# A change to a kernel

A Trainium2 kernel in raw Bass. Each change is traced through the code before it is run; then its result is given, and at the end why.

## The inputs

From the reference program:

~~~python
kernel_name = 'mk_flamingo_gated_d2_seqx_r4_47b527'
~~~

The reference program's inputs, by name, type and shape:

~~~text
x: float32 [16, 128, 512]
ctx_2048: float32 [16, 128, 512]
mask_BxS2_bk0: bool [16, 128]
g_xattn: float32 [2]
g_ffn: float32 [2]
L0_xattn_norm_w: float32 [512]
L0_xattn_wq: float32 [512, 512]
L0_xattn_wk: float32 [512, 512]
L0_xattn_wv: float32 [512, 512]
L0_xattn_wo: float32 [512, 512]
L0_xattn_wg: float32 [512, 512]
L0_ffn_weight: float32 [512, 512]
L0_ffn_bias: float32 [512]
L1_ffn_gate_w: float32 [16, 512]
L1_ffn_expert_bias: float32 [16]
L1_ffn_w1: float32 [16, 512, 352]
L1_ffn_w2: float32 [16, 352, 512]
L1_ffn_w3: float32 [16, 512, 352]
L1_ffn_sw1: float32 [512, 704]
L1_ffn_sw2: float32 [704, 512]
L1_ffn_sw3: float32 [512, 704]
~~~

## The kernel

This version passes the check below. Parts that the changes do not touch are left out, as marked.

~~~python
from contextlib import ExitStack
import concourse.bass as bass
from concourse import mybir
ALU = mybir.AluOpType
ACT = mybir.ActivationFunctionType
AX = mybir.AxisListType
F32 = mybir.dt.float32
F32R = mybir.dt.float32r
BF16 = mybir.dt.bfloat16
U8 = mybir.dt.uint8
U32 = mybir.dt.uint32
I32 = mybir.dt.int32
P = 128
NB, S, D = 16, 128, 512
KC = D // P
GB = 4
NG = NB // GB
GT = GB * S
NH, HD = 16, 32
HQ = P // HD
# ... lines 21 to 24 left out
E, I, TOPK = 16, 352, 4
EG, TOPG = 4, 2
T_ALL = NB * S
NT = T_ALL * TOPK // P + E
PADS = P
NSH = 2
UT = 4
TRIPS = NT // UT
SCALE_STEPS = 11
IC = [P, P, I - 2 * P]
RAW = 2 * KC * I + 3 * D
# ... lines 36 to 41 stand in the diff
    return pe.matmul(out, lhs(1), rhs(0), start=False, stop=last)
def program(nc, x, ctx_in, mask, g_x, g_f, norm_w, wq, wk, wv, wo, wg, fw, fb,
            gate_w, ebias, w1, w2, w3, sw1, sw2, sw3, out):
    with ExitStack() as top:
        def sb(name, shape, dt=F32):
            return top.enter_context(nc.sbuf_tensor(name, shape, dt))
        X = sb("X", [P, NB, D])
        bst = sb("bst", [P, NB, 6])
        mean = sb("mean", [P, NB])
        rstd = sb("rstd", [P, NB])
        tmp16 = sb("tmp16", [P, 7, NB])
        nhalf = sb("nhalf", [P, NB])
        identF = sb("identF", [P, P])
        identB = sb("identB", [P, P], BF16)
        onesF = sb("onesF", [P, P])
        onesB = sb("onesB", [P, P], BF16)
# ... lines 58 to 63 stand in the diff
            parts[f"passed_{e}"] = top.enter_context(nc.semaphore(f"passed_{e}"))
        attention_and_ternary(nc, parts, x, g_x, g_f, fw, fb, ctx_in, mask, norm_w, wq, wk, wv, wo, wg, sw1, sw2, sw3)
        experts(nc, parts, gate_w, ebias, w1, w2, w3, sw1, sw2, sw3, out)
def row_scale(dve, c, done, tiles, eps):
    t, bst, mean = c["tmp16"][:, :, tiles], c["bst"][:, tiles, :], c["mean"][:, tiles]
# ... lines 69 to 83 left out
def shift(dve, c, tiles):
    mean = c["mean"][:, tiles]
    return dve.scalar_tensor_tensor(out=mean, in0=mean, scalar=-1.0, in1=c["rstd"][:, tiles], op0=ALU.mult, op1=ALU.mult)
def row_power(pool, c, done, tiles, powered):
    pool.wait_ge(done, 7)
    pool.tensor_tensor(c["rstd"][:, tiles], c["tmp16"][:, 4, tiles], c["nhalf"][:, tiles], ALU.pow).then_inc(powered, 1)
def attention_and_ternary(nc, c, x, g_x, g_f, fw, fb, ctx_in, mask, norm_w, wq, wk, wv, wo, wg, sw1, sw2, sw3):
    X, identF = c["X"], c["identF"]
    with ExitStack() as st:
        def sb(name, shape, dt=F32):
            return st.enter_context(nc.sbuf_tensor(name, shape, dt))
        def sem(name):
# ... lines 96 to 102 stand in the diff
        mrow = sb("mrow", [P, GB, S], BF16)
        mask_g = sb("mask_g", [P, GB, S], U8)
        CT = sb("CT", [P, 2, D])
        xn = sb("xn", [P, 2, D])
        with ExitStack() as shortly:
            sraw = shortly.enter_context(nc.sbuf_tensor("shared_raw", [P, P + RAW], F32))
        xT = sb("xT", [P, 2, 2, KC, 2 * S], F32R)
# ... lines 110 to 115 stand in the diff
        pT = sb("pT", [P, 2, HQ, S])
# ... lines 117 to 125 left out
        uT = sb("fuT", [P, D], BF16)
# ... lines 127 to 129 left out
        mask_u8 = sb("mask_u8", [NB, S], U8)
        gates = sb("gates", [1, 4])
# ... lines 132 to 136 left out
        aCX = [CT[:, n, :] for n in range(2)] + [qT[:, 0, :, :].rearrange("p k t -> p (k t)")[:, n * D:(n + 1) * D] for n in range(2)]
# ... lines 138 to 140 left out
        T, M, SC = bank("T", 2), bank("M", 2), bank("SC", 2)
        O, REC = bank("O", 1)[0], bank("REC", 1)[0]
        mask_f = dg[0:NB, :]
# ... lines 144 to 151 left out
        NU, NH2 = NB * HQ, 2 * NB
        TILED = ("xT", "cT", "v", "g", "rc", "bc", "on", "oT", "oP", "st", "sf", "sx", "nm", "mk", "u", "uT", "fm")
# ... lines 154 to 160 stand in the diff
                nums = [int(n) if n.lstrip("-").isdigit() else n for n in nums]
                if kind in TILED:
                    nums[0] += GB * g
                    if not 0 <= nums[0] < NB:
                        continue
                elif kind in ("q", "k"):
                    nums[0] += 2 * g
                    if nums[0] >= NB // 2:
                        continue
                elif kind in ("Sa", "Sb", "pv"):
                    nums[0] += 2 * GB * g
                    if nums[0] >= NH2:
                        continue
                elif kind in ("sm", "pT"):
                    nums[0] += NQ * g
                    if nums[0] >= NU:
                        continue
                elif kind in ("ra", "rb", "rd"):
                    nums[0] += 2 * g
                    if not 0 <= nums[0] < NB // 2:
                        continue
                    nums[0] += FIRST
                elif kind in ("xa", "xb", "xd"):
                    kind = "r" + kind[1]
# ... lines 185 to 192 stand in the diff
        for g in range(NG):
            d = during.get(g, ("",) * 10)
# ... lines 195 to 206 left out
        plan += steps(
# ... lines 208 to 213 left out
            "bc.2 pv.5 on.2 oT.2 st.1 pT.12 v.3 Sa.7 pT.13 Sb.7 sm.14 sm.15 ra.0 "
            "oP.2 rb.0 pv.6 pT.14 rc.3 aS.0.0 pT.15 aT.0 rd.0 bc.3 pv.7 on.3 oT.3 u.0 aS.0.1 ag.0.0 aT.1 aS.0.2 ag.0.1 "
# ... lines 216 to 222 stand in the diff
            text = [between.get(m, "")]
# ... lines 224 to 233 left out
                text += [f"qh.{b + 2} ks.{b + 2}"]
# ... lines 235 to 243 stand in the diff
        order = {}
        for kinds in ((k,) for k in {s[0] for s in plan}):
# ... lines 246 to 248 left out
        def at(kinds, s):
            return order[kinds].get(s, 0)
        def up_to(kinds, sub, n):
            return len([s for s in list(order[kinds])[:max(n, 0)] if s[0] in sub])
        def wait(eng, sem_, n):
            if n > 0:
                eng.wait_ge(sem_, n)
        w_in = {n: sem(f"w_in_{n}") for n in ORDER}
        g_in, nw_in, mask_in, mg_in, b_in, c_in, f_in = (sem(n) for n in (
            "g_in", "nw_in", "mask_in", "mg_in", "b_in", "c_in", "f_in"))
        x_in = [sem(f"x_in{q}") for q in range(NG)]
        zeroed, consts, gates_bc, tg_ready, hg_ready, b_ready = (sem(n) for n in (
            "zeroed", "consts", "gates_bc", "tg_ready", "hg_ready", "b_ready"))
        m_ready, m_tr, m_col = sem("m_ready"), sem("m_tr"), sem("m_col")
        w_tr, w_hi, w_lo = sem("w_tr"), sem("w_hi"), sem("w_lo")
        seen, scales, powered, x_norm, mrow_ready = (sem(n) for n in ("seen", "scales", "powered", "x_norm", "mrow_ready"))
        t_fill, t_hi, t_lo, m_fill, m_act, m_dve = (sem(n) for n in ("t_fill", "t_hi", "t_lo", "m_fill", "m_act", "m_dve"))
        s_half, s_fill, s_out, p_exp, pv = (sem(n) for n in ("s_half", "s_fill", "s_out", "p_exp", "pv"))
        o_norm, r_out, o_hi, o_lo = (sem(n) for n in ("o_norm", "r_out", "o_hi", "o_lo"))
        added, biased, q_step, f_step, some_ok = (sem(n) for n in ("added", "biased", "q_step", "f_step", "some_ok"))
# ... lines 269 to 274 stand in the diff
            return (j // 2 * 2 + r % 2) * HQ + r // 2 * 2 + j % 2
# ... lines 276 to 281 left out
        def projected(eng, n, t):
            eng.wait_ge(m_fill, at(M_KINDS, (n, t, KC - 1) if n in "qk" else (n, t)))
        with nc.Block() as block:
            @block.sync
            def _(sp):
# ... lines 287 to 289 left out
                def load_w(n):
                    for o_ in range(KC):
                        sp.dma_start(raw[n][o_], dram[n][o_ * P:(o_ + 1) * P, :]).then_inc(w_in[n], 16)
                def load_ctx(p):
                    sp.dma_start(CT[:, :, :], ctx_in[2 * p:2 * p + 2].rearrange("b p d -> p b d")).then_inc(c_in, 16)
                def load_masks(g):
                    sp.dma_start(mask_g[:, :, :], mask[g * GB:(g + 1) * GB].rearrange("(a b) m -> a b m", a=1)
# ... lines 297 to 309 stand in the diff
                load_masks(0)
                load_w("g")
                load_w("o")
                load_fw(0)
                sp.dma_start(brow[:, :], fb.rearrange("(a n) -> a n", a=1).to_broadcast([P, D])).then_inc(b_in, 16)
# ... lines 315 to 317 left out
                for s in plan:
                    if s[0] == "cx":
                        b = s[1]
                        if b < 2:
                            sp.wait_ge(t_fill, at(T_KINDS, ("cT", NB - 2 + b)))
                        elif b < GB:
                            sp.wait_ge(s_fill, 4 * (NB - 2))
                        else:
# ... lines 326 to 331 stand in the diff
                        projected(sp, "k", NB // 2 - 1)
# ... lines 333 to 347 left out
            def _(pool):
# ... lines 349 to 360 left out
                pool.tensor_scalar(hg[:, :], c["tg"][:, 0:1], 0.5, None, ALU.mult).then_inc(hg_ready, 1)
# ... lines 362 to 366 left out
                for s in plan:
# ... lines 368 to 375 left out
                        pool.tensor_tensor(c["rstd"][:, tiles], c["tmp16"][:, 4, tiles], c["nhalf"][:, tiles], ALU.pow)\
# ... lines 377 to 391 left out
                        pool.tensor_scalar(brow[:, :], brow[:, :], c["tg"][:, 2:3], None, ALU.mult).then_inc(b_ready, 1)
# ... lines 393 to 399 left out
                    elif kind == "fm":
                        pool.wait_ge(m_dve, at(BY_DVE, s))
                        pool.wait_ge(biased, t + 1)
                        pool.tensor_tensor(X[:, t, :], X[:, t, :], upd[:, :], ALU.add).then_inc(added, 1)
            @block.tensor
            def _(pe):
                def weight(n):
# ... lines 407 to 416 stand in the diff
                            i = pe.transpose(RING[f % len(RING)][:, oc * P:(oc + 1) * P], raw[n][oc][:, kc * P:(kc + 1) * P],
                                             identF[:, :])
                        i.then_inc(w_tr, 1)
                def transposes(s, tf):
                    kind, t, bk = s[0], s[1], T[(tf - 1) % 2]
                    if kind == "ft":
                        for k in range(KC):
# ... lines 424 to 430 stand in the diff
                    i.then_inc(t_fill, 1)
                def project(s, mf):
# ... lines 433 to 443 left out
                    else:
                        w = W["o" if kind == "oP" else kind]
                        cols = slice(t % 2 * S, t % 2 * S + S)
                        for k in range(KC):
                            lhs = {"v": lambda h: cT[:, t // 2 % 2, h, k, cols], "g": lambda h: xT[:, t // 2 % 2, h, k, cols],
                                   "oP": lambda h: oT[:, h, k, :]}[kind]
# ... lines 450 to 469 stand in the diff
                            pe.wait_ge(c_in, 16 * (t // 2 + 1))
# ... lines 471 to 503 left out
                    elif kind in M_KINDS:
# ... lines 505 to 510 stand in the diff
                            pe.wait_ge(t_lo, at(SPLIT, ("xT" if kind == "q" else "cT", 2 * t + 1)))
                        elif kind == "v":
                            pe.wait_ge(w_lo, KC * (ORDER.index("v") + 1))
                            pe.wait_ge(t_lo, at(SPLIT, ("cT", t)))
# ... lines 515 to 563 left out
                    elif kind == "bc":
# ... lines 565 to 571 left out
                                              start=True, stop=True)
# ... lines 573 to 586 stand in the diff
                                .then_inc(w_hi, 1)
                    elif kind in T_KINDS:
                        tf = at(T_KINDS, s)
                        src = T[(tf - 1) % 2][:, :]
                        act.wait_ge(t_fill, tf)
                        if kind == "aT":
                            if t < 2:
                                projected(act, "v", NB - 1)
# ... lines 595 to 600 stand in the diff
                            dst = (xT if kind == "xT" else cT)[:, t // 2 % 2, 0, :, t % 2 * S:(t % 2 + 1) * S]
                            act.activation(dst, src.rearrange("p (k t) -> p k t", k=KC), ACT.Copy).then_inc(t_hi, 1)
                        elif kind == "pT":
                            wait(act, pv, at(PV, ("pv", t // 2 - 1)))
                            act.activation(pT[:, t % 2, :, :].rearrange("p j m -> p (j m)"), src, ACT.Copy).then_inc(t_hi, 1)
# ... lines 606 to 614 left out
                    elif kind in BY_ACT:
# ... lines 616 to 618 left out
                        if kind == "g":
                            wait(act, m_dve, at(BY_DVE, ("oP", t - 2)))
                            act.activation(gs[:, t % 2, :], src, ACT.Tanh, scale=0.5).then_inc(m_act, 1)
# ... lines 622 to 624 left out
                        else:
# ... lines 626 to 631 stand in the diff
                            act.wait_ge(t_fill, at(T_KINDS, ("xT", NB - 2 + t)))
                        else:
                            act.wait_ge(aq_lo, t - 1)
                        act.activation(axn[:, t % 2, :], X[:, t, :], ACT.Identity, scale=c["rstd"][:, t:t + 1],
                                       bias=c["mean"][:, t:t + 1]).then_inc(a_norm, 1)
# ... lines 637 to 671 left out
            def _(dve):
# ... lines 673 to 679 left out
                    mean, diff, squares, var, r1 = c["mean"][:, tiles], t[:, 0, :], t[:, 1, :], t[:, 2, :], t[:, 3, :]
# ... lines 681 to 698 left out
                    scale_step(i, 11, dve.tensor_tensor(c["rstd"][:, scaled[i]], t[:, 3, :], t[:, 5, :], ALU.mult))
# ... lines 700 to 720 left out
                    step(1, dve.tensor_scalar(u[:, :], X[:, t, :], c["mean"][:, t:t + 1], c["rstd"][:, t:t + 1],
                                              ALU.subtract, ALU.mult))
# ... lines 723 to 728 left out
                def ternary(o_):
# ... lines 730 to 740 left out
                    wait(dve, t_fill, at(T_KINDS, ("ft", o_ - 1)))
# ... lines 742 to 758 stand in the diff
                                                     in1=W[t][:, 0, kc, :].bitcast(F32), op0=ALU.mult,
                                                     op1=ALU.subtract).then_inc(w_lo, 1)
                    elif kind == "tc":
                        dve.wait_ge(a_powered, t + 1)
                        shift(dve, c, fresh[t]).then_inc(a_shift, 1)
# ... lines 764 to 774 left out
                    elif kind == "aO":
# ... lines 776 to 778 left out
                        dve.scalar_tensor_tensor(out=X[:, t, :], in0=M[(mf - 1) % 2][:, :], scalar=c["tg"][:, 1:2], in1=X[:, t, :],
                                                 op0=ALU.mult, op1=ALU.add).then_inc(m_dve, 1)
                        dve.wait_ge(m_dve, at(BY_DVE, s))
                        dve.bn_stats(c["bst"][:, t, :], X[:, t, :]).then_inc(a_seen, 1)
                    elif kind == "aT":
                        tf = at(T_KINDS, s)
# ... lines 785 to 790 stand in the diff
                        a = xT if kind == "xT" else cT
                        hi_, lo_ = (a[:, t // 2 % 2, h, :, t % 2 * S:(t % 2 + 1) * S] for h in range(2))
                        dve.tensor_tensor(lo_, T[(tf - 1) % 2][:, :].rearrange("p (k t) -> p k t", k=KC), hi_.bitcast(F32),
                                          ALU.subtract).then_inc(t_lo, 1)
# ... lines 795 to 810 left out
                        dve.tensor_scalar(xn[:, t % 2, :], X[:, t, :], c["mean"][:, t:t + 1], c["rstd"][:, t:t + 1],
                                          ALU.subtract, ALU.mult).then_inc(x_norm, 1)
# ... lines 813 to 854 left out
                    elif kind == "on":
                        dve.wait_ge(pv, at(PV, ("pv", 2 * t + 1)))
                        dve.wait_ge(r_out, t + 1)
                        dve.tensor_tensor(o[:, :], O[:, :], o[:, :], ALU.mult).then_inc(o_norm, 1)
                    elif kind == "oT":
                        hi_, lo_ = (oT[:, h, :, :].rearrange("p k t -> p (k t)") for h in range(2))
# ... lines 861 to 867 stand in the diff
        m = dict(meta=sb("m_meta", [1, META], I32),
                 pos=sb("m_pos", [P, NB, 8]), vals=sb("m_vals", [P, NB, TOPK, 3]), rows_d=rows_d, out_rows=out.rearrange("b p d -> (b p) d"),
                 stored=st.enter_context(nc.semaphore("stored")),
                 first=sb("m_first", [P, 2, D]), g_in=[st.enter_context(nc.semaphore(f"g_in{b}")) for b in range(UT)],
# ... lines 872 to 898 left out
def routing_and_shared_expert(nc, c, m, gate_w, ebias, w1, w2, w3, sw1, sw2, sw3):
    X = c["X"]
    with ExitStack() as st:
        def sb(name, shape, dt=F32):
            return st.enter_context(nc.sbuf_tensor(name, shape, dt))
        def sem(name):
            return st.enter_context(nc.semaphore(name))
        def bank(name, n):
            return [st.enter_context(nc.psum_tensor(f"{name}{i}", [P, 512], F32)) for i in range(n)]
        XT = sb("XT", [P, NG, 2, KC, GT], F32R)
        r13, r2 = raw13(m, slice(0, 1)), raw2(m, slice(0, 1))
        r1, r3 = r13[:, :, 0, :], r13[:, :, 1, :]
        W1, W3, W2 = [m["W13"][:, :, :, 0, :]], [m["W13"][:, :, :, 1, :]], [m["W2"][:, :, :, :]]
        sl = m["first"]
        h = sb("eh", [P, 1, D])
        hT = sb("ehT", [P, 2, 3, GT], F32R)
        A, B, Y = bank("eA", 2), bank("eB", 2), bank("eY", 2)
        T = Y
        L, CP = bank("eL", 1)[0], bank("eC", 1)[0]
# ... lines 918 to 920 left out
        gwT = sb("egwT", [P, KC, 2, E], F32R)
# ... lines 922 to 941 left out
        tri, bias = sb("r_tri", [P, EG, EG]), sb("r_bias", [P, E])
# ... lines 943 to 950 left out
        NX = 4
        with ExitStack() as shortly:
            before_w1, before_w3, before_w2 = (shortly.enter_context(nc.sbuf_tensor(f"before_{n}", [P, w], F32))[:, :]
                                               for n, w in (("w1", 2 * KC * I), ("w3", 2 * KC * I), ("w2", 6 * D)))
# ... lines 955 to 961 stand in the diff
            early[:, n * NB * E:(n + 1) * NB * E].rearrange("p (t e) -> p t e", t=NB) for n in range(6))
        early = early[:, 6 * NB * E:]
# ... lines 964 to 968 left out
        early = before_w2
# ... lines 970 to 974 left out
        (g_in, scales, powered, tri_ok, gt, g_hi, g_lo, bias_ps, normed, t_fill, t_hi, t_lo, logits, sig, routed,
         iotas, counted, sel_ok, meta_ok, pads_in) = (
            sem(f"e_{n}") for n in ("g_in", "scales", "powered", "tri", "gt", "g_hi", "g_lo", "bias_ps", "normed",
                                    "t_fill", "t_hi", "t_lo", "logits", "sig", "routed", "iotas", "counted", "sel_ok",
# ... lines 979 to 985 stand in the diff
        spare_ok, spot_set, spare_ps = (sem(f"e_{n}") for n in ("spare_ok", "spot_set", "spare_ps"))
        tab_a_set, tab_b_set, tab_used = (sem(f"e_{n}") for n in ("tab_a_set", "tab_b_set", "tab_used"))
        NU = NSH * NG
        ab_fill, a_out, b_out, h_hi, h_lo, y_fill, y_out = (sem(f"e{n}") for n in (
# ... lines 990 to 997 stand in the diff
        def part(b, n):
# ... lines 999 to 1002 left out
        def wait(eng, s_, n):
            if n > 0:
                eng.wait_ge(s_, n)
        with nc.Block() as block:
            @block.sync
            def _(sp):
                def load_second():
# ... lines 1010 to 1013 left out
                    sp.dma_start(r2[:, 0:2, :], sw2[b * I:b * I + 2 * P, :].rearrange("(k p) i -> p k i", p=P)).then_inc(w2_in, 16)
# ... lines 1015 to 1022 stand in the diff
                load_second()
# ... lines 1024 to 1090 left out
            def _(pe):
                def gate():
                    pe.wait_ge(g_in, 32)
                    for k in range(KC):
                        i = pe.transpose(G[:, k * E:(k + 1) * E], gw[:, k * P:(k + 1) * P], c["identF"][0:E, 0:E])
# ... lines 1096 to 1102 stand in the diff
                    else:
                        pe.wait_ge(lg_out, g)
                    for k in range(KC):
                        pe.matmul(L[0:2 * E, :], gwT[:, k, :, :].rearrange("p h e -> p (h e)"), XT[:, g, 0, k, :],
                                  start=k == 0, stop=False)
                        i = pe.matmul(L[0:E, :], gwT[:, k, 0, :], XT[:, g, 1, k, :], start=False, stop=k == KC - 1)
                    i.then_inc(lg_fill, 1)
                def logit_rows(g):
                    pe.wait_ge(lg_out, g + 1)
                    for t in range(g * GB, (g + 1) * GB):
                        i = pe.matmul(LR[:, t * E:(t + 1) * E], lgT[:, t % GB * P:(t % GB + 1) * P], fold, start=True, stop=True)
                    i.then_inc(logits, 1)
                def hidden(q, halves=(0, 1)):
                    u, ch = q // 3, q % 3
                    b, gr = u // NG, u % NG
# ... lines 1118 to 1124 stand in the diff
                        for k in range(KC):
                            x_ = mm3(pe, bk[0:IC[ch], :], lambda j: W_[:, j, k, cols],
                                     lambda j: XT[:, gr, j, k, :], k == 0, k == KC - 1)
                    if 1 in halves:
                        x_.then_inc(ab_fill, 1)
                def outer(u):
                    b = u // NG
# ... lines 1132 to 1181 left out
                def tile_experts():
                    pe.wait_ge(meta_ok, 2)
                    pe.transpose(CP[0:E + 1, 2 * P:3 * P], hot, c["identF"][:, :]).then_inc(meta_ps, 1)
                def counts():
                    pe.wait_ge(sel_ok, 1)
                    pe.wait_ge(tri_ok, 4)
# ... lines 1188 to 1205 stand in the diff
                        logit_rows(t // GB - 1)
# ... lines 1207 to 1225 left out
            def _(act):
                def split_hi(b, n):
                    raw, hi, _ = part(b, n)
                    if b:
                        act.wait_ge(w13_in if n < 2 else w2_in, 32)
                    else:
                        act.wait_ge(c["sw13_in"] if n < 2 else c["sw2_in"], 32)
                    act.activation(hi, raw, ACT.Copy).then_inc(w_hi, 1)
# ... lines 1234 to 1237 left out
                def gated(q):
# ... lines 1239 to 1244 left out
                    act.activation(hT[0:n, 0, q % 3, :], h[0:n, 0, :], ACT.Copy).then_inc(h_hi, 1)
                def norm(t):
# ... lines 1247 to 1270 stand in the diff
                        logits_out(t // GB - 1)
# ... lines 1272 to 1274 left out
                act.wait_ge(logits, NG)
# ... lines 1276 to 1294 left out
            def _(dve):
# ... lines 1296 to 1354 left out
                    step(dve.tensor_scalar(total[:, 1, :], total[:, 1, :], c["tg"][:, 3:4], None, ALU.mult))
# ... lines 1356 to 1485 left out
                def gated(q):
# ... lines 1487 to 1489 left out
                    dve.tensor_tensor(h[0:n, 0, :], B[q % 2][0:n, :], sl[0:n, q % 2, :], ALU.mult).then_inc(b_out, 1)
# ... lines 1491 to 1514 stand in the diff
                        gated(t // GB - 1)
# ... lines 1516 to 1555 left out
                        dve.scalar_tensor_tensor(out=X[:, tt, :], in0=Y[n % 2][:, :], scalar=c["tg"][:, 3:4],
                                                 in1=X[:, tt, :], op0=ALU.mult, op1=ALU.add).then_inc(y_out, 1)
def expert_tiles(nc, c, m, w1, w2, w3):
    identF = c["identF"]
    with ExitStack() as st:
        def sb(name, shape, dt=F32):
            return st.enter_context(nc.sbuf_tensor(name, shape, dt))
        def sem(name):
            return st.enter_context(nc.semaphore(name))
        def bank(name, n):
            return [st.enter_context(nc.psum_tensor(f"{name}{i}", [P, 512], F32)) for i in range(n)]
# ... lines 1567 to 1572 left out
        xT = sb("t_xT", [P, 2, 2, KC, P], F32R)
# ... lines 1574 to 1584 left out
        g_in = m["g_in"]
# ... lines 1586 to 1819 left out
~~~

## The check

Each version is built for the chip and then run in the instruction-level simulator with its race detector on. The run must end, and the outputs must be finite and agree with the reference within bounds. A version can fail by a data race, a semaphore race, a deadlock, NaN or inf, wrong values, a read of memory that it has not written, or a refusal by the build. The simulator fills memory that was never written with NaN and refuses most reads of bytes that still belong to an earlier tile.

## Change 1, to the kernel above

~~~diff
--- before.py
+++ after.py
@@ -36,6 +36,7 @@
 AT_FIRST, AT_NEXT, AT_PLACE, AT_USE = 0, NT + 1, 2 * NT + 1, 3 * NT + 2
 AT_ONE, AT_TWO, AT_TRIPS = AT_USE + TRIPS, AT_USE + TRIPS + 1, AT_USE + TRIPS + 2
 META = AT_TRIPS + 1
+EARLY, XT_PAD, ROWS_PAD = 2, 2560, 432
 def mm3(pe, out, lhs, rhs, first, last):
     pe.matmul(out, lhs(0), rhs(0), start=first, stop=False)
     pe.matmul(out, lhs(0), rhs(1), start=False, stop=False)
@@ -58,6 +59,8 @@
         tg = sb("tg", [P, 4])
         parts = dict(X=X, bst=bst, mean=mean, rstd=rstd, tmp16=tmp16, identF=identF, identB=identB, onesF=onesF,
                      onesB=onesB, nhalf=nhalf, tg=tg)
+        parts["rows_d"] = nc.dram_tensor("rows_d", [T_ALL + PADS, D], F32, kind="Internal").ap()
+        parts["row_out"] = [top.enter_context(nc.semaphore(f"row_out{b}")) for b in range(GB)]
         for n in ("sw13_in", "sw2_in"):
             parts[n] = top.enter_context(nc.semaphore(n))
         for e in ("pool", "sp", "dve", "act"):
@@ -96,7 +99,11 @@
             return st.enter_context(nc.semaphore(name))
         def bank(name, n):
             return [st.enter_context(nc.psum_tensor(f"{name}{i}", [P, 512], F32)) for i in range(n)]
-        W = {n: sb(f"W{n}", [P, 2, KC, D], F32R) for n in "kqvgo"}
+        W = {n: sb(f"W{n}", [P, 2, KC, D], F32R) for n in "kqv"}
+        with ExitStack() as shortly:
+            xt0 = shortly.enter_context(nc.sbuf_tensor("columns_first", [P, XT_PAD + 2 * KC * GT], F32R))[:, XT_PAD:]
+        XT0 = xt0.rearrange("p (h k t) -> p h k t", h=2, k=KC)
+        W.update({n: sb(f"W{n}", [P, 2, KC, D], F32R) for n in "go"})
         nw = sb("nw", [P, KC])
         hg = sb("hg", [P, 1])
         mcol = sb("mcol", [P, NB])
@@ -110,6 +117,9 @@
         cT = sb("cT", [P, 2, 2, KC, 2 * S], F32R)
         qT = sb("qT", [P, 2, KC, 2 * S])
         kT = sb("kT", [P, 2, KC, 2 * S])
+        with ExitStack() as shortly:
+            rows = shortly.enter_context(nc.sbuf_tensor("rows_first", [P, ROWS_PAD + GB * D], F32))[:, ROWS_PAD:]
+        rows = c["rows"] = rows.rearrange("p (b d) -> p b d", b=GB)
         va = sb("va", [P, NH, HD])
         gs = sb("gs", [P, 2, D])
         pr = sb("pr", [P, 2, HQ, S])
@@ -154,7 +164,7 @@
         def steps(text, g):
             out = []
             for word in text.split():
-                if word == "sw":
+                if word in ("sw", "gt", "mf"):
                     out.append((word, 0))
                     continue
                 kind, *nums = word.split(".")
@@ -185,8 +195,9 @@
                 out.append((kind, *nums))
             return out
         NQ, FIRST = GB * HQ, 3
-        start = ("W.k cT.0 cT.1 W.q sx.0 sx.1 sx.2 sx.3 xa.0 k.0.0 k.0.1 W.v xb.0 k.0.2 k.0.3 xd.0 nm.0 nm.1 W.g xT.0 xT.1 "
-                 "mk.0 mk.1 mk.2 mk.3 q.0.0 q.0.1 nm.2 nm.3 W.o q.0.2 q.0.3 ")
+        start = ("W.k Wh.k Wl.k mf cT.0 cT.1 gt W.q Wh.q Wl.q sx.0 sx.1 sx.2 sx.3 xa.0 k.0.0 k.0.1 W.v Wh.v Wl.v.0.1 xb.0 Wl.v.2.3 "
+                 "k.0.2 k.0.3 xd.0 nm.0 nm.1 W.g Wh.g.0.1.2 Wl.g.0 xT.0 xT.1 Wh.g.3 Wl.g.1.2.3 mk.0 mk.1 mk.2 mk.3 q.0.0 q.0.1 nm.2 nm.3 "
+                 "W.o Wh.o Wl.o q.0.2 q.0.3 ")
         during = {0: ("sx.4 sx.5 sx.6 sx.7", "xa.1", "fq.0 xb.1", "xd.1", "ft.0 fq.1 fg.0", "ft.1 fq.2 fg.1",
                       "sx.8 sx.9 ft.2 sx.10 sx.11 fg.2", "fq.3 sx.12 sx.13 sx.14 sx.15 xa.2", "ft.3 xb.2 fg.3", "xd.2")}
         plan = steps(start, 0)
@@ -216,7 +227,8 @@
             "oP.3 uT.0 u.1 fm.0 ", NG - 1)
         between = {2: "uT.-3", 3: "sf.-4", 4: "fm.-3 st.-2", 6: "st.-1", 8: "ra.-1 sf.-3", 10: "rb.-1", 12: "rd.-1 u.-2", 17: "uT.-2",
                    18: "u.-1", 20: "fm.-2", 23: "uT.-1", 25: "sf.-2", 26: "fm.-1", 28: "sw", 30: "sf.-1", 32: "ta.1", 34: "tb.1", 36: "tc.1",
-                   44: "ta.2", 48: "tb.2", 50: "tc.2", 52: "ta.3", 56: "tb.3", 58: "tc.3"}
+                   44: "ta.2", 48: "tb.2", 50: "tc.2", 52: "ta.3", 54: "rn.0", 56: "tb.3 rn.1", 58: "tc.3", 60: "rT.0",
+                   62: "rT.1"}
         MS = NB * KC
         for m in range(MS):
             b, n = m // KC, m % KC
@@ -235,9 +247,10 @@
             if n == KC - 1 and b + GB < NB:
                 text += [f"cx.{b + GB}"]
             plan += steps(" ".join(text), NG)
+        plan += steps("rn.2 rn.3", NG)
         fresh = [slice(0, 3 * GB), slice(3 * GB, NB), slice(0, 2 * GB), slice(2 * GB, 3 * GB)]
         scaled = [slice(0, GB), slice(GB, 2 * GB), slice(2 * GB, NB)] + [slice(2 * p, 2 * p + 2) for p in range(NB // 2)]
-        SPLIT, T_KINDS = ("xT", "cT", "aT"), ("xT", "cT", "aT", "pT", "uT", "ft")
+        SPLIT, T_KINDS = ("xT", "cT", "aT", "rT"), ("xT", "cT", "aT", "rT", "pT", "uT", "ft")
         BY_ACT, BY_DVE = ("q", "k", "g", "fg"), ("v", "oP", "fm", "aO")
         M_KINDS, X_UPD, STATS = BY_ACT + BY_DVE, ("oP", "fm"), ("sx", "st", "sf")
         PV = ("pv", "bc")
@@ -269,6 +282,7 @@
         ac_in = [sem(f"ac_in{n}") for n in range(GB)]
         a_norm, aq_hi, ak_hi, aq_lo, as_fill, as_hi, as_lo, as_used, a_scales, a_powered, a_seen, a_shift = (sem(n) for n in (
             "a_norm", "aq_hi", "ak_hi", "aq_lo", "as_fill", "as_hi", "as_lo", "as_used", "a_scales", "a_powered", "a_seen", "a_shift"))
+        row_ready = sem("row_ready")
         U_STEPS, F_STEPS, A_STEPS = 6, 8, 7
         RING = SC + [O, REC]
         def col_of(j, r):
@@ -297,13 +311,13 @@
                                  .to_broadcast([P, GB, S])).then_inc(mg_in, 16)
                 def load_fw(o_):
                     sp.dma_start(u[:, :], fw[o_ * P:(o_ + 1) * P, :]).then_inc(f_in, 16)
+                load_w("k")
+                sp.dma_start(mask_u8[:, :], mask).then_inc(mask_in, 16)
                 sp.dma_start(gates[:, 0:2], g_x.rearrange("(a n) -> a n", a=1)).then_inc(g_in, 16)
                 sp.dma_start(gates[:, 2:4], g_f.rearrange("(a n) -> a n", a=1)).then_inc(g_in, 16)
-                load_w("k")
+                load_ctx(0)
                 with nc.allow_non_contiguous_dma(reason="512 scales once"):
                     sp.dma_start(nw[:, :], norm_w.rearrange("(k p) -> p k", p=P)).then_inc(nw_in, 16)
-                sp.dma_start(mask_u8[:, :], mask).then_inc(mask_in, 16)
-                load_ctx(0)
                 load_w("q")
                 load_x(0)
                 load_w("v")
@@ -326,6 +340,9 @@
                             sp.wait_ge(t_fill, at(T_KINDS, ("aT", b - GB)))
                             sp.wait_ge(aq_lo, b - GB + 1)
                         sp.dma_start(aCX[b % GB], ctx_in[b]).then_inc(ac_in[b % GB], 16)
+                    elif s[0] == "rn":
+                        sp.wait_ge(row_ready, s[1] + 1)
+                        sp.dma_start(c["rows_d"][s[1] * P:(s[1] + 1) * P, :], rows[:, s[1], :]).then_inc(c["row_out"][s[1]], 16)
                     elif s[0] == "sw":
                         projected(sp, "g", NB - 1)
                         projected(sp, "v", NB - 1)
@@ -407,10 +424,6 @@
                     pe.wait_ge(w_in[n], 16 * KC)
                     for kc in range(KC):
                         f = KC * ORDER.index(n) + kc
-                        if f == 0:
-                            pe.wait_ge(tg_ready, 1)
-                        if f == 1:
-                            pe.wait_ge(m_col, 1)
                         wait(pe, w_hi, f - len(RING) + 1)
                         wait(pe, w_lo, f - len(RING) + 1)
                         for oc in range(KC):
@@ -424,7 +437,7 @@
                             i = pe.transpose(bk[:, :].bitcast(BF16)[:, k * P:(k + 1) * P], uT[:, k * P:(k + 1) * P],
                                              c["identB"][:, :])
                     else:
-                        src = {"aT": lambda k: aCX[t % GB][:, k * P:(k + 1) * P], "xT": lambda k: xn[:, t % 2, k * P:(k + 1) * P], "cT": lambda k: CT[:, t % 2, k * P:(k + 1) * P],
+                        src = {"rT": lambda k: rows[:, t, k * P:(k + 1) * P], "aT": lambda k: aCX[t % GB][:, k * P:(k + 1) * P], "xT": lambda k: xn[:, t % 2, k * P:(k + 1) * P], "cT": lambda k: CT[:, t % 2, k * P:(k + 1) * P],
                                "pT": lambda k: pr[:, t % 2, k, :], "uT": lambda k: u[:, k * P:(k + 1) * P]}[kind]
                         for k in range(KC):
                             i = pe.transpose(bk[:, k * P:(k + 1) * P], src(k), identF[:, :])
@@ -450,20 +463,23 @@
                             i = mm3(pe, bk[:, :], lhs, lambda h: w[:, h, k, :], k == 0, k == KC - 1)
                     i.then_inc(m_fill, 1)
                 pe.wait_ge(consts, 3)
-                pe.wait_ge(g_in, 32)
-                pe.matmul(SC[0][:, 0:4], c["onesF"][0:1, :], gates[0:1, :], start=True, stop=True).then_inc(gates_bc, 1)
-                pe.wait_ge(m_ready, 1)
-                pe.transpose(SC[1][:, 0:NB], mask_f, identF[0:NB, 0:NB]).then_inc(m_tr, 1)
                 for s in plan:
                     kind, t = s[0], s[1]
                     if kind == "W":
                         weight(t)
+                    elif kind == "gt":
+                        pe.wait_ge(g_in, 32)
+                        pe.matmul(M[0][:, 0:4], c["onesF"][0:1, :], gates[0:1, :], start=True, stop=True).then_inc(gates_bc, 1)
+                        pe.wait_ge(m_ready, 1)
+                        pe.transpose(M[1][:, 0:NB], mask_f, identF[0:NB, 0:NB]).then_inc(m_tr, 1)
                     elif kind in T_KINDS:
                         tf = at(T_KINDS, s)
                         wait(pe, t_hi, tf - 2)
                         wait(pe, t_lo, up_to(T_KINDS, SPLIT, tf - 2))
                         if kind == "xT":
                             pe.wait_ge(x_norm, t + 1)
+                        elif kind == "rT":
+                            pe.wait_ge(row_ready, t + 1)
                         elif kind == "aT":
                             pe.wait_ge(ac_in[t % GB], 16 * (t // GB + 1))
                         elif kind == "cT":
@@ -505,6 +521,10 @@
                         mf = at(M_KINDS, s)
                         wait(pe, m_act, up_to(M_KINDS, BY_ACT, mf - 2))
                         wait(pe, m_dve, up_to(M_KINDS, BY_DVE, mf - 2))
+                        if mf == 1:
+                            pe.wait_ge(tg_ready, 1)
+                        if mf == 2:
+                            pe.wait_ge(m_col, 1)
                         if kind in ("q", "k"):
                             n = ORDER.index(kind)
                             pe.wait_ge(w_lo, KC * (n + 1))
@@ -573,14 +593,17 @@
                         i.then_inc(pv, 1)
             @block.scalar
             def _(act):
-                act.wait_ge(gates_bc, 1)
-                act.activation(c["tg"][:, :], SC[0][:, 0:4], ACT.Tanh).then_inc(tg_ready, 1)
-                act.wait_ge(nw_in, 16)
-                act.wait_ge(hg_ready, 1)
                 for s in plan:
                     kind, t = s[0], s[1]
-                    if kind == "W":
-                        for kc in range(KC):
+                    if kind == "gt":
+                        act.wait_ge(gates_bc, 1)
+                        act.activation(c["tg"][:, :], M[0][:, 0:4], ACT.Tanh).then_inc(tg_ready, 1)
+                    elif kind == "Wh":
+                        if t == "q":
+                            act.wait_ge(nw_in, 16)
+                        if t == "o":
+                            act.wait_ge(hg_ready, 1)
+                        for kc in s[2:] or range(KC):
                             f = KC * ORDER.index(t) + kc
                             act.wait_ge(w_tr, f + 1)
                             act.activation(W[t][:, 0, kc, :], RING[f % len(RING)][:, :], ACT.Copy, scale=scale_of(t, kc))\
@@ -595,6 +618,11 @@
                             else:
                                 summed(act, KC * (t - 2) + KC - 1)
                             act.activation(avT[:, t % 2, 0, :], src, ACT.Copy).then_inc(t_hi, 1)
+                        elif kind == "rT":
+                            projected(act, "g", NB - 1)
+                            projected(act, "oP", NB - 1)
+                            act.activation(XT0[:, 0, :, t * P:(t + 1) * P], src.rearrange("p (k n) -> p k n", k=KC), ACT.Copy)\
+                                .then_inc(t_hi, 1)
                         elif kind in SPLIT:
                             wait(act, m_fill, max(at(M_KINDS, (n, b)) for n in "gv" for b in (t // 2 * 2 - 4, t // 2 * 2 - 3)))
                             wait(act, m_fill, max(at(M_KINDS, (n, t // 2 - 2, KC - 1)) for n in "qk"))
@@ -626,6 +654,13 @@
                             wait(act, s_out, 8 * (2 * t - 2))
                             act.activation((qT if kind == "q" else kT)[:, t % 2, s[2], :], src[:, 0:2 * S], ACT.Copy)\
                                 .then_inc(m_act, 1)
+                    elif kind == "rn":
+                        act.wait_ge(a_shift, 3)
+                        act.wait_ge(m_dve, at(BY_DVE, ("oP", NB - 1)))
+                        act.wait_ge(t_fill, at(T_KINDS, ("pT", NU - 1)))
+                        act.wait_ge(pv, at(PV, ("pv", NH2 - 1)))
+                        act.activation(rows[:, t, :], X[:, t, :], ACT.Identity, scale=c["rstd"][:, t:t + 1],
+                                       bias=c["mean"][:, t:t + 1]).then_inc(row_ready, 1)
                     elif kind == "an":
                         act.wait_ge(a_shift, 1 if t < fresh[0].stop else 2)
                         if t < 2:
@@ -742,17 +777,21 @@
                     step(7, dve.tensor_scalar(uT[:, :], u[:, :], -1.0, None, ALU.max))
                     wait(dve, m_fill, at(M_KINDS, ("fg", o_ - 1)))
                     dve.tensor_scalar(dg[:, :], identF[:, :], sm[:, 1, o_:o_ + 1], None, ALU.mult).then_inc(f_step, 1)
-                dve.wait_ge(mask_in, 16)
-                dve.tensor_copy(mask_f, mask_u8[:, :]).then_inc(m_ready, 1)
-                dve.wait_ge(m_tr, 1)
-                dve.tensor_copy(mcol[:, :], SC[1][:, 0:NB]).then_inc(m_col, 1)
-                dve.wait_ge(nw_in, 16)
-                dve.wait_ge(hg_ready, 1)
                 dve.wait_ge(consts, 3)
                 for s in plan:
                     kind, t = s[0], s[1]
-                    if kind == "W":
-                        for kc in range(KC):
+                    if kind == "mf":
+                        dve.wait_ge(mask_in, 16)
+                        dve.tensor_copy(mask_f, mask_u8[:, :]).then_inc(m_ready, 1)
+                    elif kind == "gt":
+                        dve.wait_ge(m_tr, 1)
+                        dve.tensor_copy(mcol[:, :], M[1][:, 0:NB]).then_inc(m_col, 1)
+                    elif kind == "Wl":
+                        if t == "q":
+                            dve.wait_ge(nw_in, 16)
+                        if t == "o":
+                            dve.wait_ge(hg_ready, 1)
+                        for kc in s[2:] or range(KC):
                             f = KC * ORDER.index(t) + kc
                             dve.wait_ge(w_hi, f + 1)
                             dve.scalar_tensor_tensor(out=W[t][:, 1, kc, :], in0=RING[f % len(RING)][:, :], scalar=scale_of(t, kc),
@@ -785,6 +824,11 @@
                         dve.wait_ge(t_hi, tf)
                         dve.tensor_tensor(avT[:, t % 2, 1, :], T[(tf - 1) % 2][:, :], avT[:, t % 2, 0, :].bitcast(F32), ALU.subtract)\
                             .then_inc(t_lo, 1)
+                    elif kind == "rT":
+                        tf = at(T_KINDS, s)
+                        dve.wait_ge(t_hi, tf)
+                        dve.tensor_tensor(XT0[:, 1, :, t * P:(t + 1) * P], T[(tf - 1) % 2][:, :].rearrange("p (k n) -> p k n", k=KC),
+                                          XT0[:, 0, :, t * P:(t + 1) * P].bitcast(F32), ALU.subtract).then_inc(t_lo, 1)
                     elif kind in SPLIT:
                         tf = at(T_KINDS, s)
                         dve.wait_ge(t_hi, tf)
@@ -861,7 +905,7 @@
                         dve.wait_ge(o_hi, t + 1)
                         dve.tensor_tensor(lo_, o[:, :], hi_.bitcast(F32), ALU.subtract).then_inc(o_lo, 1)
 def experts(nc, c, gate_w, ebias, w1, w2, w3, sw1, sw2, sw3, out):
-    rows_d = nc.dram_tensor("rows_d", [T_ALL + PADS, D], F32, kind="Internal").ap()
+    rows_d = c["rows_d"]
     with ExitStack() as st:
         def sb(name, shape, dt=F32):
             return st.enter_context(nc.sbuf_tensor(name, shape, dt))
@@ -955,7 +999,7 @@
         for W_, n, k, w in ((W1, "W1", KC, I), (W3, "W3", KC, I), (W2, "W2", 3, D)):
             W_.append(sb(f"e{n}1", [P, 2, k, w], F32R))
         early = before_w1
-        xn = early[:, 0:NX * D].rearrange("p (b d) -> p b d", b=NX)
+        xn = c["rows"]
         zrow = early[:, NX * D:(NX + 1) * D]
         early = before_w3
         above, same, before0, before1, s, sel = (
@@ -979,7 +1023,7 @@
                                     "meta_ok", "pads_in"))
         shifted = sem("e_shifted")
         meta_ps = sem("e_meta_ps")
-        row_out = [sem(f"e_row_out{b}") for b in range(NX)]
+        row_out = c["row_out"]
         w13_in, w2_in, w_hi, w_lo = sem("ew13_in"), sem("ew2_in"), sem("ew_hi"), sem("ew_lo")
         lg_fill, lg_out, table_ok = sem("e_lg_fill"), sem("e_lg_out"), sem("e_table_ok")
         x13_in, x2_in, x13_hi = sem("ex13_in"), sem("ex2_in"), sem("ex13_hi")
@@ -990,8 +1034,7 @@
             "ab_fill", "a_out", "b_out", "h_hi", "h_lo", "y_fill", "y_out"))
         stored = m["stored"]
         PARTS = 4
-        FIRST_SPLIT_AT, FIRST_LOW_AT = (1, 4, 5), (0, 1, 5, 6)
-        ROWS_DVE = 3
+        FIRST_LOW_AT = (3, 5, 6, 7)
         SPLIT_AT = (8, 9, 13, 14)
         EXPERT_AT = (20, 21, 22, 23)
         TABLE_AT = {12 + n: (2 * n, 2 * n + 1) for n in range(NB // 2)}
@@ -1015,8 +1058,8 @@
                     sp.dma_start(r2[0:IC[2], 2, :], sw2[b * I + 2 * P:(b + 1) * I, :]).then_inc(w2_in, 16)
                 sp.dma_start(gw, gate_w).then_inc(g_in, 16)
                 sp.dma_start(b1[:, :], ebias.rearrange("(a n) -> a n", a=1)).then_inc(g_in, 16)
-                for t in range(NB):
-                    sp.wait_ge(normed, t + 1)
+                for t in range(NX, NB):
+                    sp.wait_ge(normed, t - NX + 1)
                     sp.dma_start(m["rows_d"][t * P:(t + 1) * P, :], xn[:, t % NX, :]).then_inc(row_out[t % NX], 16)
                 sp.wait_ge(iotas, 1)
                 sp.dma_start(m["rows_d"][T_ALL:T_ALL + PADS, :], zrow).then_inc(pads_in, 16)
@@ -1096,7 +1139,7 @@
                     i.then_inc(gt, 1)
                     pe.matmul(L[:, 0:E], c["onesF"][0:1, :], b1[:, :], start=True, stop=True).then_inc(bias_ps, 1)
                 def logit(g):
-                    pe.wait_ge(t_lo, GB * (g + 1))
+                    pe.wait_ge(t_lo, GB * (g + 1) - EARLY)
                     if g == 0:
                         pe.wait_ge(g_lo, 2)
                         pe.wait_ge(routed, 1)
@@ -1118,7 +1161,7 @@
                     if gr == 0 and ch == 0:
                         pe.wait_ge(w_lo, PARTS * b + 2)
                     if b == 0 and ch == 0:
-                        pe.wait_ge(t_lo, GB * (gr + 1))
+                        pe.wait_ge(t_lo, GB * (gr + 1) - EARLY)
                     wait(pe, b_out, q - 1)
                     cols = slice(ch * P, ch * P + IC[ch])
                     for W_, bk in [((W1[b], A[q % 2]), (W3[b], B[q % 2]))[n] for n in halves]:
@@ -1188,18 +1231,20 @@
                     chosen = selB[:, :, :].rearrange("p t e -> p (t e)")
                     pe.matmul(PT, triB[:, :], chosen, start=True, stop=True)
                     pe.matmul(CT_, c["onesB"][:, :], chosen, start=True, stop=True).then_inc(counted, 1)
-                for t in range(NB):
-                    pe.wait_ge(normed, t + 1)
-                    if t >= 2:
-                        pe.wait_ge(t_lo, t - 1)
+                for t in range(EARLY, NB):
+                    wait(pe, normed, t - NX + 1)
+                    wait(pe, t_lo, t - 1 - EARLY)
                     for k in range(KC):
                         i = pe.transpose(T[t % 2][:, k * P:(k + 1) * P], xn[:, t % NX, k * P:(k + 1) * P], c["identF"][:, :])
                     i.then_inc(t_fill, 1)
-                    if t == 1:
+                    if t == 3:
                         gate()
-                    if t % GB == 1 and t > GB:
+                    if t == GB + 1:
+                        logit(0)
+                        hidden(0, (0,))
+                    if t % GB == 1 and t > 2 * GB:
                         logit(t // GB - 1)
-                    if t % GB == 2 and t > GB:
+                    if t % GB == 2 and t > 2 * GB:
                         hidden(t // GB - 1, (0,))
                     if t % GB == 3 and t > GB:
                         hidden(t // GB - 1, (1,))
@@ -1247,24 +1292,27 @@
                     if t == 3 * GB:
                         act.wait_ge(shifted, 1)
                     if t >= NX:
-                        act.wait_ge(t_fill, t - NX + 1)
+                        wait(act, t_fill, t - NX + 1 - EARLY)
                         act.wait_ge(row_out[t % NX], 16 * (t // NX))
                     act.activation(xn[:, t % NX, :], X[:, t, :], ACT.Identity, scale=c["rstd"][:, t:t + 1],
                                    bias=c["mean"][:, t:t + 1]).then_inc(normed, 1)
-                split_hi(0, 0)
-                for t in range(NB):
-                    if t == 2:
+                norm(NX)
+                for t in range(EARLY, NB):
+                    act.wait_ge(t_fill, t + 1 - EARLY)
+                    act.activation(XT[:, t // GB, 0, :, t % GB * P:(t % GB + 1) * P], T[t % 2][:, :].rearrange("p (k n) -> p k n", k=KC),
+                                   ACT.Copy).then_inc(t_hi, 1)
+                    if t == 5:
+                        split_hi(0, 1)
+                    for n in {2: (), 3: (5,), 4: (6,), 5: (7,), 6: (8, 9)}.get(t, (t + 3,)):
+                        if n < NB:
+                            norm(n)
+                    if t == 3:
                         act.wait_ge(gt, 1)
                         act.activation(gwT[:, :, 0, :], G.rearrange("p (k e) -> p k e", k=KC), ACT.Copy).then_inc(g_hi, 1)
-                    act.wait_ge(t_fill, t + 1)
-                    act.activation(XT[:, t // GB, 0, :, t % GB * P:(t % GB + 1) * P], T[t % 2][:, :].rearrange("p (k n) -> p k n", k=KC),
-                                   ACT.Copy).then_inc(t_hi, 1)
-                    if t == 0:
-                        act.wait_ge(normed, ROWS_DVE)
-                    if t + 3 < NB:
-                        norm(t + 3)
-                    if t in FIRST_SPLIT_AT:
-                        split_hi(0, 1 + FIRST_SPLIT_AT.index(t))
+                        split_hi(0, 0)
+                    if t == 6:
+                        split_hi(0, 2)
+                        split_hi(0, 3)
                     if t == 2 * GB - 1:
                         act.wait_ge(w_lo, PARTS)
                     if t % GB == 1 and t > GB:
@@ -1491,24 +1539,21 @@
                     dve.wait_ge(h_hi, q + 1)
                     dve.tensor_tensor(hT[0:n, 1, q % 3, :], h[0:n, 0, :], hT[0:n, 0, q % 3, :].bitcast(F32),
                                       ALU.subtract).then_inc(h_lo, 1)
-                for t in range(ROWS_DVE):
-                    dve.tensor_scalar(xn[:, t, :], X[:, t, :], c["rstd"][:, t:t + 1], c["mean"][:, t:t + 1], ALU.mult, ALU.add)\
-                        .then_inc(normed, 1)
                 dve.tensor_tensor(fold, c["identF"][0:2 * E, 0:E], c["identF"][0:2 * E, E:2 * E], ALU.add).then_inc(g_lo, 1)
                 row_scale(dve, c, scales, slice(3 * GB, NB), 1e-5)
-                for t in range(NB):
-                    if t == 2:
+                for t in range(EARLY, NB):
+                    if t == GB:
+                        dve.wait_ge(powered, 1)
+                        shift(dve, c, slice(3 * GB, NB)).then_inc(shifted, 1)
+                    dve.wait_ge(t_hi, t + 1 - EARLY)
+                    dve.tensor_tensor(XT[:, t // GB, 1, :, t % GB * P:(t % GB + 1) * P], T[t % 2][:, :].rearrange("p (k n) -> p k n", k=KC),
+                                      XT[:, t // GB, 0, :, t % GB * P:(t % GB + 1) * P].bitcast(F32), ALU.subtract).then_inc(t_lo, 1)
+                    if t == 3:
                         dve.wait_ge(g_hi, 1)
                         dve.tensor_tensor(gwT[:, :, 1, :], G.rearrange("p (k e) -> p k e", k=KC),
                                           gwT[:, :, 0, :].bitcast(F32), ALU.subtract).then_inc(g_lo, 1)
                         dve.wait_ge(bias_ps, 1)
                         dve.tensor_copy(bias[:, :], L[:, 0:E]).then_inc(routed, 1)
-                    if t == GB:
-                        dve.wait_ge(powered, 1)
-                        shift(dve, c, slice(3 * GB, NB)).then_inc(shifted, 1)
-                    dve.wait_ge(t_hi, t + 1)
-                    dve.tensor_tensor(XT[:, t // GB, 1, :, t % GB * P:(t % GB + 1) * P], T[t % 2][:, :].rearrange("p (k n) -> p k n", k=KC),
-                                      XT[:, t // GB, 0, :, t % GB * P:(t % GB + 1) * P].bitcast(F32), ALU.subtract).then_inc(t_lo, 1)
                     if t in FIRST_LOW_AT:
                         split_lo(FIRST_LOW_AT.index(t), 0)
                     if t % GB == GB - 1 and t > GB:
~~~

### Trace

1. Hunks in order.
   - Constants `EARLY, XT_PAD, ROWS_PAD = 2, 2560, 432`.
   - `rows_d` (DRAM) and four `row_out` semaphores move into `parts`.
   - `W` is split into "kqv" then "go", with `XT0` laid over what follows Wv.
   - `rows` is laid over what follows `kT`.
   - `steps` admits "gt" and "mf". `start` separates W, Wh and Wl. New `rn.0..3` and `rT.0,1`.
   - `SPLIT` and `T_KINDS` gain "rT"; new semaphore `row_ready`.
   - SP: load order, and `rn` stores of rows 0 to 3.
   - PE: gate broadcast and mask transpose go from SC to M banks; `tg_ready` and `m_col` waits move to `mf == 1, 2`.
   - Act and DVE: `gt`, `mf`, `Wh`, `Wl`, `rT`; Act `rn`.
   - Routing: `xn = c["rows"]`, loops start at 2, waits fall by `EARLY`, splits and norms are rescheduled, and the DVE norms of rows 0 to 2 go.

2. Extent of `XT0`. Pad 2560 elements is 10240 bytes; 2*4*512 elements is 16384 bytes. Wg is 16384 bytes and Wo the next 16384. `XT0` covers bytes 10240 to 26624: the tail of Wg and the head of Wo. Act's rT has `projected(act, "g", NB - 1)` and `projected(act, "oP", NB - 1)` before its write, so the last PE reads of both weights are complete. DVE's low half waits `t_hi, tf`. Whether another buffer also lies there sits in left-out lines 132 to 140.

3. Does `XT0` meet `XT[:, 0]`? Layouts agree: `[2, KC, GT]` contiguous, tile t at columns t*P. The address depends on allocations in left-out lines 872 to 898, so it cannot be formed. Tiles 0 and 1 of group 0 are otherwise unwritten in routing, so the pass depends on 2560 being that offset; no printed line contradicts it.

4. Extent of `rows`: elements 432 to 2480 after `kT`. `va` is 0 to 512, `gs` 512 to 1536, `pr` 1536 to 2560 (HQ = 4). So it touches va, gs and pr, and stops before pT. Readers: `pv` reads va, closed by `act.wait_ge(pv, ... NH2 - 1)`; pT transposes read pr, closed by `t_fill ... ("pT", NU - 1)`; gs is tied to oP by Act's own `wait(act, m_dve, ... ("oP", t - 2))`, closed by the wait for the last oP. Three aliases and three waits match.

5. Are the statistics ready at rn? `fresh[2]` is tiles 0 to 7 and is the third shift; `tc.2` sits at m = 50, rn.0 at 54, with `a_shift, 3`. The aO update precedes `bn_stats`, which feeds `a_seen`, then scales, power, shift. X of tiles 0 to 3 is therefore final. tc.3 touches tiles 8 to 11 only.

6. The rn and rT handshakes. Act raises `row_ready` to 1..4; SP waits s[1]+1 and stores; PE rT waits t+1 for rows 0 and 1 at m = 60 and 62. The last cx is cx.15 at m = 47, so SP does not block context loads. The T bank index and `t_hi`/`t_lo` counts come from `at` and `up_to` over the enlarged tuples, and every engine takes rT before its SPLIT branch.

7. Start order and deadlock. PE: W.k (f 0..3; no positive ring wait), cT.0, cT.1, gt. Act: Wh.k, cT, gt. DVE: Wl.k, mf, cT, gt. PE gt waits `m_ready`, given by DVE mf, which needs only `mask_in`. Pool stops at hg until `tg_ready`; of the printed prerequisites only `consts` comes from Pool. No cycle appears.

8. M[0] and M[1]: can k.0.0 overwrite the gates before tanh reads them? The first M step uses M[0] and waits `tg_ready`; the second uses M[1] and waits `m_col`. Both bank reads are finished, so no PSUM collision, which the Trainium skill's PSUM page describes for two engines on one bank and quadrant.

9. Ring: W.q f=4 waits w_hi 1, w_lo 1; Wh.k and Wl.k are earlier. W.v f=8..11 waits up to 8, all from q. W.g f=15 waits 12, and Wl.v.2.3 is earlier. W.o f=19 waits 16, met by Wh.g.3 and Wl.g.1.2.3, which precede. Partial lists keep kc ascending, so counts name the right slice.

10. Removed waits: `nw_in` is now at Wh.q/Wl.q, `hg_ready` at Wh.o/Wl.o. If `scale_of("k")` used nw or hg, k would read it ahead of the wait for it; that definition is in left-out lines 144 to 151.

11. Routing, first trips. Act norm(4) waits t_fill -1 (none) and row_out[0] 16. PE t=2, 3: no positive waits; rows 2 and 3 were written in the earlier block. t=4 waits normed 1 and t_lo 1 (tile 2, same bank). norm(6) at Act t=4 waits t_fill 1, which is tile 2, the owner of slot 2. norm(7) waits 2, tile 3. Slots 0 and 1 were read by rT, and 16 on row_out closes their stores.

12. Middle and last. Act t=6 does norm(8): t_fill 3 is tile 4, row_out[0] 32 from SP's t=4 store on normed 1. norm(9): t_fill 4, tile 5. Then t+3: t=9 does norm(12), with `shifted` raised by DVE at t=4. t=12 does norm(15), t_fill 10, tile 11. PE t=15 waits normed 12, exactly tiles 4 to 15. SP's last wait is 12 too.

13. Gate and logits. PE gate after t=3; Act hi at t=3, then norm(5), `gt`, g_hi; DVE after its low t=3 waits g_hi, then routed. logit(0) at t=5 wants t_lo 2 (tiles 2, 3), g_lo 2 (fold plus gwT), routed 1. logit(3), if called later, wants 14 of 14.

14. Could hidden(0,(0,)) at PE t=5 hang on w_lo 2? DVE gives part 0 at t=3 and part 1 at t=5; part 1 needs Act's split_hi(0,1), placed before logits_out(0). PE has already issued transposes of t=5 and logit(0). Parts 2 and 3 come at Act t=6, DVE t=6 and 7; Act's `w_lo, PARTS` at t=7 follows its own t_hi. No cycle.

15. `normed` now has Act as its only incrementer and `row_out[b]` has only SP's DMAs, each waited at a multiple of 16 before the next store in that slot. No ambiguous wait is found.

16. Weighing: no printed line yields a fault. Unproved are the aligned constants 2560 and 432 against unseen allocations. The riskiest new access is Act's write to `XT0` over Wg and Wo, closed by `projected(act, "oP", NB - 1)` with its g partner. The forecast is a pass.

Verdict before the run: it passes the check (chance of passing: 73 in 100).

### Result

The version read memory that it had not written, or went out of bounds.

~~~text
RuntimeError: Attempt to read data for sbuf tensor XT (id: 68) accessed memory that's potentially conflicting with
  - columns_first (line 104, 
~~~

## Why change 1 failed

Another version passed the same check. Against the failing version:

~~~diff
--- before.py
+++ after.py
@@ -102,7 +102,7 @@
         W = {n: sb(f"W{n}", [P, 2, KC, D], F32R) for n in "kqv"}
         with ExitStack() as shortly:
             xt0 = shortly.enter_context(nc.sbuf_tensor("columns_first", [P, XT_PAD + 2 * KC * GT], F32R))[:, XT_PAD:]
-        XT0 = xt0.rearrange("p (h k t) -> p h k t", h=2, k=KC)
+        XT0 = c["XT0"] = xt0.rearrange("p (h k t) -> p h k t", h=2, k=KC)
         W.update({n: sb(f"W{n}", [P, 2, KC, D], F32R) for n in "go"})
         nw = sb("nw", [P, KC])
         hg = sb("hg", [P, 1])
@@ -950,6 +950,7 @@
         def bank(name, n):
             return [st.enter_context(nc.psum_tensor(f"{name}{i}", [P, 512], F32)) for i in range(n)]
         XT = sb("XT", [P, NG, 2, KC, GT], F32R)
+        columns = [c["XT0"]] + [XT[:, g, :, :, :] for g in range(1, NG)]
         r13, r2 = raw13(m, slice(0, 1)), raw2(m, slice(0, 1))
         r1, r3 = r13[:, :, 0, :], r13[:, :, 1, :]
         W1, W3, W2 = [m["W13"][:, :, :, 0, :]], [m["W13"][:, :, :, 1, :]], [m["W2"][:, :, :, :]]
@@ -1146,9 +1147,9 @@
                     else:
                         pe.wait_ge(lg_out, g)
                     for k in range(KC):
-                        pe.matmul(L[0:2 * E, :], gwT[:, k, :, :].rearrange("p h e -> p (h e)"), XT[:, g, 0, k, :],
+                        pe.matmul(L[0:2 * E, :], gwT[:, k, :, :].rearrange("p h e -> p (h e)"), columns[g][:, 0, k, :],
                                   start=k == 0, stop=False)
-                        i = pe.matmul(L[0:E, :], gwT[:, k, 0, :], XT[:, g, 1, k, :], start=False, stop=k == KC - 1)
+                        i = pe.matmul(L[0:E, :], gwT[:, k, 0, :], columns[g][:, 1, k, :], start=False, stop=k == KC - 1)
                     i.then_inc(lg_fill, 1)
                 def logit_rows(g):
                     pe.wait_ge(lg_out, g + 1)
@@ -1167,7 +1168,7 @@
                     for W_, bk in [((W1[b], A[q % 2]), (W3[b], B[q % 2]))[n] for n in halves]:
                         for k in range(KC):
                             x_ = mm3(pe, bk[0:IC[ch], :], lambda j: W_[:, j, k, cols],
-                                     lambda j: XT[:, gr, j, k, :], k == 0, k == KC - 1)
+                                     lambda j: columns[gr][:, j, k, :], k == 0, k == KC - 1)
                     if 1 in halves:
                         x_.then_inc(ab_fill, 1)
                 def outer(u):
@@ -1299,7 +1300,7 @@
                 norm(NX)
                 for t in range(EARLY, NB):
                     act.wait_ge(t_fill, t + 1 - EARLY)
-                    act.activation(XT[:, t // GB, 0, :, t % GB * P:(t % GB + 1) * P], T[t % 2][:, :].rearrange("p (k n) -> p k n", k=KC),
+                    act.activation(columns[t // GB][:, 0, :, t % GB * P:(t % GB + 1) * P], T[t % 2][:, :].rearrange("p (k n) -> p k n", k=KC),
                                    ACT.Copy).then_inc(t_hi, 1)
                     if t == 5:
                         split_hi(0, 1)
@@ -1546,8 +1547,8 @@
                         dve.wait_ge(powered, 1)
                         shift(dve, c, slice(3 * GB, NB)).then_inc(shifted, 1)
                     dve.wait_ge(t_hi, t + 1 - EARLY)
-                    dve.tensor_tensor(XT[:, t // GB, 1, :, t % GB * P:(t % GB + 1) * P], T[t % 2][:, :].rearrange("p (k n) -> p k n", k=KC),
-                                      XT[:, t // GB, 0, :, t % GB * P:(t % GB + 1) * P].bitcast(F32), ALU.subtract).then_inc(t_lo, 1)
+                    dve.tensor_tensor(columns[t // GB][:, 1, :, t % GB * P:(t % GB + 1) * P], T[t % 2][:, :].rearrange("p (k n) -> p k n", k=KC),
+                                      columns[t // GB][:, 0, :, t % GB * P:(t % GB + 1) * P].bitcast(F32), ALU.subtract).then_inc(t_lo, 1)
                     if t == 3:
                         dve.wait_ge(g_hi, 1)
                         dve.tensor_tensor(gwT[:, :, 1, :], G.rearrange("p (k e) -> p k e", k=KC),
~~~

The early block writes tiles 0 and 1 of group 0 through one handle, `XT0[:, 0, :, t * P:(t + 1) * P]` and its low half, which views the short-lived tensor `columns_first`. Routing starts its transposes at `EARLY` = 2, so nothing in it writes columns 0 to 255 of `XT[:, 0]`. Yet `logit(0)` streams all 512 columns through `XT[:, g, 0, k, :]` and `hidden` through `XT[:, gr, j, k, :]`. The message says the read for `XT` meets bytes that still belong to `columns_first`. That is the decisive rule: the checker refuses most reads under one tensor name of bytes last written under another. The first such read in program order is likely the `logit(0)` matmul; the message does not name the reader.

The repair stores `c["XT0"]`, builds `columns` with it as entry 0, and passes it to every printed writer and reader of group 0. Reader and early writer then share one tensor.

Whether a chip is harmed depends on whether `XT` begins at 2560 elements past Wv, which lies in allocations not printed. If the addresses coincide (the word "conflicting" points only to an overlap), the bytes are the intended ones and the repair only satisfies the checker's ownership rule; if they did not, the old reads would be wrong. Not run on a chip.

The trace in hindsight. Step 3 went wrong. It saw that tiles 0 and 1 "are otherwise unwritten in routing" and closed on "no printed line contradicts it", treating address equality as the only question. The name under which the bytes were written was never compared with the name under which they are read: `XT0` belongs to `columns_first`, the matmul operand to `XT`. The check's own sentence, refusing bytes that still belong to an earlier tile, with the printed `XT = sb("XT", ...)` and `XT[:, g, 0, k, :]`, showed it at any offset: equal addresses give a conflict, unequal ones leave bytes that nothing printed wrote under `XT`. Step 13 counted the `t_lo` waits correctly and step 14 the `w_lo` waits, but neither asked about columns 0 to 255. The contrast was in the diff: `xn = c["rows"]` carries the early handle across, and no such line exists for `XT`. Step 16 then ranked the write to `XT0` as the riskiest access, when the later read was.

To carry over. When a change fills part of a buffer early through an overlaid tensor, check every later read of those bytes for the handle it uses: this checker refuses most reads under a new tensor's name even if the addresses were chosen to match.
